# A change to a kernel

A Trainium2 kernel in Tile for eight cores. Each change is traced through the code before it is run; then its result is given, and at the end why.

## The inputs

From the reference program:

~~~python
kernel_name = 'mk_flamingo_gated_d1_seqx_r4_92af99'
~~~

The reference program's inputs, by name, type and shape, before any split over the cores:

~~~text
x: bfloat16 [4, 512, 512]
ctx_2048: bfloat16 [4, 512, 512]
g_xattn: bfloat16 [1]
g_ffn: bfloat16 [1]
L0_xattn_Wq: bfloat16 [512, 512]
L0_xattn_bq: bfloat16 [512]
L0_xattn_Wk: bfloat16 [512, 512]
L0_xattn_bk: bfloat16 [512]
L0_xattn_Wv: bfloat16 [512, 512]
L0_xattn_bv: bfloat16 [512]
L0_xattn_Wo: bfloat16 [512, 512]
L0_xattn_bo: bfloat16 [512]
L0_ffn_weight: bfloat16 [512, 512]
L0_ffn_scale_weight: bfloat16 [512]
L0_ffn_bias: bfloat16 [512]
~~~

## The kernel

This version passes the check below.

~~~python
import concourse.bass as bass
import concourse.tile as tile
from concourse import mybir
from concourse.kernels.custom_comms.mesh import tile_mesh_allgather_device
BF = mybir.dt.bfloat16
F32 = mybir.dt.float32
ALU = mybir.AluOpType
ACTF = mybir.ActivationFunctionType
AX = mybir.AxisListType
def input_shard_spec():
    return {
        "x": (("core_a", "core_b"), "hbm", None),
        "ctx_2048": (("core_a", "core_b"), "hbm", None),
    }
def kernel(tc, ins, outs):
    nc = tc.nc
    out = outs[0]
    with (
        tc.sbuf_pool(name="const", bufs=1) as cst,
        tc.sbuf_pool(name="work", bufs=2) as wk,
        tc.psum_pool(name="ptr", bufs=2) as ptr,
        tc.psum_pool(name="pmm", bufs=4) as pmm,
        tc.psum_pool(name="pres", bufs=2) as pres,
    ):
        x_flat = ins["x"][:, :, :].flatten_outer_dims().rearrange("(t p) d -> p t d", p=128)
        c_flat = ins["ctx_2048"][:, :, :].flatten_outer_dims().rearrange("(t p) d -> p t d", p=128)
        ctx = cst.tile([128, 2, 512], BF, name="ctx")
        xs = cst.tile([128, 2, 512], BF, name="xs")
        nc.sync.dma_start(out=ctx[:], in_=c_flat)
        wn = {}
        def load_w(key):
            w = cst.tile([128, 4, 512], BF, name="wn_" + key)
            nc.sync.dma_start(out=w[:], in_=ins[key][:, :].rearrange("(c p) i -> p c i", p=128))
            wn[key] = w
        load_w("L0_xattn_Wk")
        nc.sync.dma_start(out=xs[:], in_=x_flat)
        load_w("L0_xattn_Wq")
        load_w("L0_xattn_Wv")
        load_w("L0_xattn_Wo")
        load_w("L0_ffn_weight")
        gg = cst.tile([128, 2], BF, name="gg")
        nc.gpsimd.dma_start(out=gg[:, 0:1], in_=ins["g_xattn"][:].unsqueeze(0).broadcast_to([128, 1]))
        nc.gpsimd.dma_start(out=gg[:, 1:2], in_=ins["g_ffn"][:].unsqueeze(0).broadcast_to([128, 1]))
        bias = cst.tile([128, 5, 512], BF, name="bias")
        braw = cst.tile([1, 5, 512], BF, name="braw")
        scr = cst.tile([4, 128], BF, name="scr")
        nc.gpsimd.dma_start(out=scr[:], in_=ins["L0_ffn_scale_weight"][:].rearrange("(c p) -> c p", p=128))
        for i, k in enumerate(["L0_xattn_bk", "L0_xattn_bq", "L0_xattn_bv", "L0_xattn_bo", "L0_ffn_bias"]):
            nc.gpsimd.dma_start(out=braw[:, i, :], in_=ins[k][:].unsqueeze(0))
        ident = cst.tile([128, 128], BF, name="ident")
        nc.gpsimd.memset(ident[:], 0.0)
        nc.gpsimd.affine_select(out=ident[:], in_=ident[:], compare_op=ALU.not_equal, fill=1.0,
                                base=0, pattern=[[-1, 128]], channel_multiplier=1)
        negid = cst.tile([128, 128], BF, name="negid")
        nc.vector.tensor_scalar(negid[:], ident[:], -1.0, None, op0=ALU.mult)
        ones_row = cst.tile([128, 128], BF, name="ones_row")
        nc.vector.memset(ones_row[:], 0.0)
        nc.vector.memset(ones_row[0:1, :], 1.0)
        nc.vector.memset(bias[:], 0.0)
        blk1 = cst.tile([128, 128], BF, name="blk1")
        nc.vector.memset(blk1[:], 0.0)
        for r in range(4):
            nc.vector.memset(blk1[32 * r:32 * r + 32, 32 * r:32 * r + 32], 1.0)
        mL = cst.tile([128, 4, 2, 16], BF, name="mL")
        mR = cst.tile([128, 16, 2, 16], BF, name="mR")
        nc.gpsimd.memset(mL[:], 0.0)
        nc.gpsimd.affine_select(out=mL[:], in_=mL[:], compare_op=ALU.not_equal, fill=1.0,
                                base=0, pattern=[[0, 4], [-1, 2], [0, 16]], channel_multiplier=1)
        nc.gpsimd.memset(mR[:], 0.0)
        nc.gpsimd.affine_select(out=mR[:], in_=mR[:], compare_op=ALU.not_equal, fill=-1e30,
                                base=-1, pattern=[[0, 16], [1, 2], [0, 16]], channel_multiplier=1)
        mhalf = cst.tile([128, 2], F32, name="mhalf")
        nc.gpsimd.memset(mhalf[:], -0.5)
        tg = cst.tile([128, 2], F32, name="tg")
        nc.scalar.activation(tg[:], gg[:], ACTF.Tanh)
        nc.vector.tensor_copy(bias[0:1, 0:3, :], braw[:, 0:3, :])
        nc.vector.tensor_scalar(bias[0:1, 3, :], braw[:, 3, :], tg[0:1, 0:1], None, op0=ALU.mult)
        nc.vector.tensor_scalar(bias[0:1, 4, :], braw[:, 4, :], tg[0:1, 1:2], None, op0=ALU.mult)
        scp = ptr.tile([128, 4], BF, name="tr", tag="tr")
        nc.tensor.transpose(scp[:], scr[:], ident[0:4, 0:4])
        sc = cst.tile([128, 4], F32, name="sc")
        nc.vector.tensor_scalar(sc[:], scp[:], tg[:, 1:2], None, op0=ALU.mult)
        def evac(eng, o, i):
            if eng == "a":
                nc.scalar.copy(o, i)
            else:
                nc.vector.tensor_copy(o, i)
        def transpose_w(src, engs, name):
            dst = cst.tile([128, 4, 512], BF, name=name)
            for half in range(2):
                ps = ptr.tile([128, 2, 4, 128], BF, name="tr", tag="tr")
                for a in range(2):
                    ic = half * 2 + a
                    for oc in range(4):
                        nc.tensor.transpose(ps[:, a, oc, :], src[:, oc, ic * 128:(ic + 1) * 128], ident[:])
                evac(engs[half], dst[:, 2 * half:2 * half + 2, :], ps[:].rearrange("p a c o -> p a (c o)"))
            return dst
        def transpose_act(src, eng, name):
            dst = wk.tile([128, 4, 128], BF, name=name, tag=name)
            ps = ptr.tile([128, 4, 128], BF, name="tr", tag="tr")
            for c in range(4):
                nc.tensor.transpose(ps[:, c, :], src[:, c * 128:(c + 1) * 128], ident[:])
            evac(eng, dst[:], ps[:])
            return dst
        def layernorm(src, dst):
            st = wk.tile([128, 6], F32, name="st", tag="st")
            mv = wk.tile([128, 2], F32, name="mv", tag="mv")
            ve = wk.tile([128, 1], F32, name="ve", tag="ve")
            rs = wk.tile([128, 1], F32, name="rs", tag="rs")
            nc.vector.bn_stats(st[:], src)
            nc.vector.bn_aggr(mv[:], st[:])
            nc.vector.tensor_scalar(ve[:], mv[:, 1:2], 1e-5, None, op0=ALU.add)
            nc.gpsimd.tensor_tensor(rs[:], ve[:], mhalf[:, 0:1], op=ALU.pow)
            nc.vector.tensor_scalar(dst, src, mv[:, 0:1], rs[:], op0=ALU.subtract, op1=ALU.mult)
        def project(actT, wT, bi, name):
            ps = pmm.tile([128, 512], F32, name="mm", tag="mm")
            nc.tensor.matmul(ps[:], ones_row[:], bias[:, bi, :], start=True, stop=False)
            for c in range(4):
                nc.tensor.matmul(ps[:], actT[:, c, :], wT[:, c, :], start=False, stop=c == 3)
            nat = wk.tile([128, 512], BF, name=name, tag=name)
            nc.scalar.copy(nat[:], ps[:])
            return nat
        def to_heads(nat, name):
            o = wk.tile([128, 32, 16], BF, name=name, tag=name)
            nc.vector.transpose(o[:].rearrange("p t h -> p h t"), nat[:].rearrange("p (h d) -> p h d", d=32))
            return o
        cT = [transpose_act(ctx[:, t, :], "a", "cT") for t in range(2)]
        wkT = transpose_w(wn["L0_xattn_Wk"], "av", "wkT")
        kT = [to_heads(project(cT[t], wkT, 0, "kn"), "kT") for t in range(2)]
        xT = []
        for t in range(2):
            xn = wk.tile([128, 512], BF, name="xn", tag="xn")
            layernorm(xs[:, t, :], xn[:])
            xT.append(transpose_act(xn, "a", "xT"))
        wqT = transpose_w(wn["L0_xattn_Wq"], "av", "wqT")
        qT = [to_heads(project(xT[t], wqT, 1, "qn"), "qT") for t in range(2)]
        wvT = transpose_w(wn["L0_xattn_Wv"], "av", "wvT")
        vP = []
        for t in range(2):
            vt = to_heads(project(cT[t], wvT, 2, "vn"), "vt")
            v2 = wk.tile([128, 16, 32], BF, name="v2", tag="v2")
            nc.vector.transpose(v2[:], vt[:].rearrange("p (a t) h -> p a (t h)", t=2))
            vP.append(v2)
        for oc in range(4):
            nc.gpsimd.tensor_scalar(wn["L0_ffn_weight"][:, oc, :], wn["L0_ffn_weight"][:, oc, :],
                                    sc[:, oc:oc + 1], 1.0, op0=ALU.mult, op1=ALU.mult)
        at = []
        for t in range(2):
            q = qT[t][:].rearrange("p t h -> p (t h)")
            k = kT[t][:].rearrange("p t h -> p (t h)")
            s = pmm.tile([128, 16, 32], F32, name="mm", tag="mm")
            sf = s[:].rearrange("p a c -> p (a c)")
            nc.tensor.matmul(sf, mL[:].rearrange("p r t h -> p (r t h)"), mR[:].rearrange("p a t g -> p (a t g)"),
                             start=True, stop=True, skip_group_check=True)
            for p in range(16):
                for r in range(4):
                    rr = slice(32 * r, 32 * r + 32)
                    cc = slice(32 * p, 32 * p + 32)
                    nc.tensor.matmul(s[rr, p, :], q[rr, cc], k[rr, cc], start=False, stop=True,
                                     skip_group_check=True)
            mx = wk.tile([128, 16], BF, name="mx", tag="mx")
            nc.vector.tensor_reduce(mx[:], s[:], axis=AX.X, op=ALU.max)
            nc.tensor.matmul(s[:], negid[:], mx[:].unsqueeze(2).broadcast_to([128, 16, 32]), start=False, stop=True,
                             skip_group_check=True)
            pr = wk.tile([128, 512], BF, name="pr", tag="pr")
            nc.scalar.activation(pr[:], sf, ACTF.Exp)
            pT = wk.tile([128, 512], BF, name="pT", tag="pT")
            nc.vector.transpose(pT[:], pr[:])
            sm = pmm.tile([128, 512], F32, name="mm", tag="mm")
            nc.tensor.matmul(sm[:], blk1[:], pT[:], start=True, stop=True)
            rc = wk.tile([128, 512], F32, name="rc", tag="rc")
            nc.vector.reciprocal(rc[:], sm[:])
            pv = pmm.tile([128, 512], F32, name="mm", tag="mm")
            for p in range(16):
                for r in range(4):
                    rr = slice(32 * r, 32 * r + 32)
                    cc = slice(32 * p, 32 * p + 32)
                    nc.tensor.matmul(pv[rr, cc], vP[t][rr, p, :], pT[rr, cc], start=True, stop=True,
                                     skip_group_check=True)
            o = wk.tile([128, 16, 32], BF, name="o", tag="o")
            nc.vector.scalar_tensor_tensor(
                out=o[:].rearrange("p h t -> p t h"), in0=pv[:].rearrange("p (t h) -> p t h", h=16),
                scalar=tg[:, 0:1], in1=rc[:].rearrange("p (t h) -> p t h", h=16),
                op0=ALU.mult, op1=ALU.mult)
            an = wk.tile([128, 512], BF, name="an", tag="an")
            nc.vector.transpose(an[:], o[:].rearrange("p h t -> p (h t)"))
            at.append(transpose_act(an, "a", "aT"))
        woT = transpose_w(wn["L0_xattn_Wo"], "av", "woT")
        wfT = transpose_w(wn["L0_ffn_weight"], "av", "wfT")
        for t in range(2):
            res = pres.tile([128, 512], F32, name="res", tag="res")
            nc.tensor.matmul(res[:], ident[:], xs[:, t, :], start=True, stop=False, skip_group_check=True)
            nc.tensor.matmul(res[:], ones_row[:], bias[:, 3, :], start=False, stop=False, skip_group_check=True)
            for c in range(4):
                nc.tensor.matmul(res[:], at[t][:, c, :], woT[:, c, :], start=False, stop=c == 3, skip_group_check=True)
            xn2 = wk.tile([128, 512], BF, name="xn2", tag="xn2")
            layernorm(res[:], xn2[:])
            x2T = transpose_act(xn2, "a", "x2T")
            nc.tensor.matmul(res[:], ones_row[:], bias[:, 4, :], start=False, stop=False, skip_group_check=True)
            for c in range(4):
                nc.tensor.matmul(res[:], x2T[:, c, :], wfT[:, c, :], start=False, stop=c == 3, skip_group_check=True)
            y = wk.tile([128, 512], BF, name="y", tag="y")
            nc.scalar.copy(y[:], res[:])
            every = cst.tile([128, 8, 512], BF, name="every%d" % t)
            tile_mesh_allgather_device(tc, every[:], y[:], "R p f -> S p R f",
                                       replica_groups=[list(range(8))])
            ov = out[:, :, :].flatten_outer_dims().rearrange("(r t p) f -> t p r f", r=8, t=2)
            nc.sync.dma_start(out=ov[t], in_=every[:])
~~~

## The check

Each version is built for the chip and then run in the instruction-level simulator with its race detector on. The run must end, and the outputs must be finite and agree with the reference within bounds. A version can fail by a data race, a semaphore race, a deadlock, NaN or inf, wrong values, a read of memory that it has not written, or a refusal by the build. The simulator fills memory that was never written with NaN and refuses most reads of bytes that still belong to an earlier tile. Tile gives a tile its slot at its first write; tiles of one tag take their slots in the order in which the code first writes them, while other ready work may be reordered; a deadlock over slots is found when the kernel is built.

## Change 1, to the kernel above

~~~diff
--- before.py
+++ after.py
@@ -1,16 +1,24 @@
 import concourse.bass as bass
 import concourse.tile as tile
 from concourse import mybir
-from concourse.kernels.custom_comms.mesh import tile_mesh_allgather_device
+from concourse.replica_groups import get_cc_xor_peer_info
 BF = mybir.dt.bfloat16
 F32 = mybir.dt.float32
 ALU = mybir.AluOpType
 ACTF = mybir.ActivationFunctionType
 AX = mybir.AxisListType
+GROUP = [list(range(8))]
 def input_shard_spec():
+    rows = (("core_a", "core_b", "hbm"), None)
     return {
         "x": (("core_a", "core_b"), "hbm", None),
         "ctx_2048": (("core_a", "core_b"), "hbm", None),
+        "L0_xattn_Wq": rows,
+        "L0_xattn_Wk": rows,
+        "L0_xattn_Wv": rows,
+        "L0_xattn_Wo": rows,
+        "L0_ffn_weight": rows,
+        "L0_ffn_scale_weight": (("core_a", "core_b", "hbm"),),
     }
 def kernel(tc, ins, outs):
     nc = tc.nc
@@ -26,183 +34,217 @@
         c_flat = ins["ctx_2048"][:, :, :].flatten_outer_dims().rearrange("(t p) d -> p t d", p=128)
         ctx = cst.tile([128, 2, 512], BF, name="ctx")
         xs = cst.tile([128, 2, 512], BF, name="xs")
-        nc.sync.dma_start(out=ctx[:], in_=c_flat)
-        wn = {}
-        def load_w(key):
-            w = cst.tile([128, 4, 512], BF, name="wn_" + key)
-            nc.sync.dma_start(out=w[:], in_=ins[key][:, :].rearrange("(c p) i -> p c i", p=128))
-            wn[key] = w
-        load_w("L0_xattn_Wk")
-        nc.sync.dma_start(out=xs[:], in_=x_flat)
-        load_w("L0_xattn_Wq")
-        load_w("L0_xattn_Wv")
-        load_w("L0_xattn_Wo")
-        load_w("L0_ffn_weight")
+        wkq = cst.tile([128, 512], BF, name="wkq")
+        wof = cst.tile([128, 512], BF, name="wof")
+        wv = cst.tile([64, 512], BF, name="wv")
         gg = cst.tile([128, 2], BF, name="gg")
-        nc.gpsimd.dma_start(out=gg[:, 0:1], in_=ins["g_xattn"][:].unsqueeze(0).broadcast_to([128, 1]))
-        nc.gpsimd.dma_start(out=gg[:, 1:2], in_=ins["g_ffn"][:].unsqueeze(0).broadcast_to([128, 1]))
-        bias = cst.tile([128, 5, 512], BF, name="bias")
-        braw = cst.tile([1, 5, 512], BF, name="braw")
-        scr = cst.tile([4, 128], BF, name="scr")
-        nc.gpsimd.dma_start(out=scr[:], in_=ins["L0_ffn_scale_weight"][:].rearrange("(c p) -> c p", p=128))
-        for i, k in enumerate(["L0_xattn_bk", "L0_xattn_bq", "L0_xattn_bv", "L0_xattn_bo", "L0_ffn_bias"]):
-            nc.gpsimd.dma_start(out=braw[:, i, :], in_=ins[k][:].unsqueeze(0))
-        ident = cst.tile([128, 128], BF, name="ident")
-        nc.gpsimd.memset(ident[:], 0.0)
-        nc.gpsimd.affine_select(out=ident[:], in_=ident[:], compare_op=ALU.not_equal, fill=1.0,
-                                base=0, pattern=[[-1, 128]], channel_multiplier=1)
-        negid = cst.tile([128, 128], BF, name="negid")
-        nc.vector.tensor_scalar(negid[:], ident[:], -1.0, None, op0=ALU.mult)
-        ones_row = cst.tile([128, 128], BF, name="ones_row")
-        nc.vector.memset(ones_row[:], 0.0)
-        nc.vector.memset(ones_row[0:1, :], 1.0)
-        nc.vector.memset(bias[:], 0.0)
-        blk1 = cst.tile([128, 128], BF, name="blk1")
-        nc.vector.memset(blk1[:], 0.0)
-        for r in range(4):
-            nc.vector.memset(blk1[32 * r:32 * r + 32, 32 * r:32 * r + 32], 1.0)
-        mL = cst.tile([128, 4, 2, 16], BF, name="mL")
-        mR = cst.tile([128, 16, 2, 16], BF, name="mR")
-        nc.gpsimd.memset(mL[:], 0.0)
-        nc.gpsimd.affine_select(out=mL[:], in_=mL[:], compare_op=ALU.not_equal, fill=1.0,
-                                base=0, pattern=[[0, 4], [-1, 2], [0, 16]], channel_multiplier=1)
-        nc.gpsimd.memset(mR[:], 0.0)
-        nc.gpsimd.affine_select(out=mR[:], in_=mR[:], compare_op=ALU.not_equal, fill=-1e30,
-                                base=-1, pattern=[[0, 16], [1, 2], [0, 16]], channel_multiplier=1)
-        mhalf = cst.tile([128, 2], F32, name="mhalf")
-        nc.gpsimd.memset(mhalf[:], -0.5)
-        tg = cst.tile([128, 2], F32, name="tg")
-        nc.scalar.activation(tg[:], gg[:], ACTF.Tanh)
-        nc.vector.tensor_copy(bias[0:1, 0:3, :], braw[:, 0:3, :])
-        nc.vector.tensor_scalar(bias[0:1, 3, :], braw[:, 3, :], tg[0:1, 0:1], None, op0=ALU.mult)
-        nc.vector.tensor_scalar(bias[0:1, 4, :], braw[:, 4, :], tg[0:1, 1:2], None, op0=ALU.mult)
-        scp = ptr.tile([128, 4], BF, name="tr", tag="tr")
-        nc.tensor.transpose(scp[:], scr[:], ident[0:4, 0:4])
-        sc = cst.tile([128, 4], F32, name="sc")
-        nc.vector.tensor_scalar(sc[:], scp[:], tg[:, 1:2], None, op0=ALU.mult)
-        def evac(eng, o, i):
-            if eng == "a":
-                nc.scalar.copy(o, i)
-            else:
-                nc.vector.tensor_copy(o, i)
-        def transpose_w(src, engs, name):
-            dst = cst.tile([128, 4, 512], BF, name=name)
-            for half in range(2):
-                ps = ptr.tile([128, 2, 4, 128], BF, name="tr", tag="tr")
-                for a in range(2):
-                    ic = half * 2 + a
-                    for oc in range(4):
-                        nc.tensor.transpose(ps[:, a, oc, :], src[:, oc, ic * 128:(ic + 1) * 128], ident[:])
-                evac(engs[half], dst[:, 2 * half:2 * half + 2, :], ps[:].rearrange("p a c o -> p a (c o)"))
-            return dst
-        def transpose_act(src, eng, name):
-            dst = wk.tile([128, 4, 128], BF, name=name, tag=name)
-            ps = ptr.tile([128, 4, 128], BF, name="tr", tag="tr")
-            for c in range(4):
-                nc.tensor.transpose(ps[:, c, :], src[:, c * 128:(c + 1) * 128], ident[:])
-            evac(eng, dst[:], ps[:])
-            return dst
-        def layernorm(src, dst):
-            st = wk.tile([128, 6], F32, name="st", tag="st")
-            mv = wk.tile([128, 2], F32, name="mv", tag="mv")
-            ve = wk.tile([128, 1], F32, name="ve", tag="ve")
-            rs = wk.tile([128, 1], F32, name="rs", tag="rs")
-            nc.vector.bn_stats(st[:], src)
-            nc.vector.bn_aggr(mv[:], st[:])
-            nc.vector.tensor_scalar(ve[:], mv[:, 1:2], 1e-5, None, op0=ALU.add)
-            nc.gpsimd.tensor_tensor(rs[:], ve[:], mhalf[:, 0:1], op=ALU.pow)
-            nc.vector.tensor_scalar(dst, src, mv[:, 0:1], rs[:], op0=ALU.subtract, op1=ALU.mult)
-        def project(actT, wT, bi, name):
-            ps = pmm.tile([128, 512], F32, name="mm", tag="mm")
-            nc.tensor.matmul(ps[:], ones_row[:], bias[:, bi, :], start=True, stop=False)
-            for c in range(4):
-                nc.tensor.matmul(ps[:], actT[:, c, :], wT[:, c, :], start=False, stop=c == 3)
-            nat = wk.tile([128, 512], BF, name=name, tag=name)
-            nc.scalar.copy(nat[:], ps[:])
-            return nat
-        def to_heads(nat, name):
-            o = wk.tile([128, 32, 16], BF, name=name, tag=name)
-            nc.vector.transpose(o[:].rearrange("p t h -> p h t"), nat[:].rearrange("p (h d) -> p h d", d=32))
-            return o
-        cT = [transpose_act(ctx[:, t, :], "a", "cT") for t in range(2)]
-        wkT = transpose_w(wn["L0_xattn_Wk"], "av", "wkT")
-        kT = [to_heads(project(cT[t], wkT, 0, "kn"), "kT") for t in range(2)]
-        xT = []
-        for t in range(2):
-            xn = wk.tile([128, 512], BF, name="xn", tag="xn")
-            layernorm(xs[:, t, :], xn[:])
-            xT.append(transpose_act(xn, "a", "xT"))
-        wqT = transpose_w(wn["L0_xattn_Wq"], "av", "wqT")
-        qT = [to_heads(project(xT[t], wqT, 1, "qn"), "qT") for t in range(2)]
-        wvT = transpose_w(wn["L0_xattn_Wv"], "av", "wvT")
-        vP = []
-        for t in range(2):
-            vt = to_heads(project(cT[t], wvT, 2, "vn"), "vt")
-            v2 = wk.tile([128, 16, 32], BF, name="v2", tag="v2")
-            nc.vector.transpose(v2[:], vt[:].rearrange("p (a t) h -> p a (t h)", t=2))
-            vP.append(v2)
-        for oc in range(4):
-            nc.gpsimd.tensor_scalar(wn["L0_ffn_weight"][:, oc, :], wn["L0_ffn_weight"][:, oc, :],
-                                    sc[:, oc:oc + 1], 1.0, op0=ALU.mult, op1=ALU.mult)
-        at = []
-        for t in range(2):
-            q = qT[t][:].rearrange("p t h -> p (t h)")
-            k = kT[t][:].rearrange("p t h -> p (t h)")
-            s = pmm.tile([128, 16, 32], F32, name="mm", tag="mm")
-            sf = s[:].rearrange("p a c -> p (a c)")
-            nc.tensor.matmul(sf, mL[:].rearrange("p r t h -> p (r t h)"), mR[:].rearrange("p a t g -> p (a t g)"),
-                             start=True, stop=True, skip_group_check=True)
-            for p in range(16):
-                for r in range(4):
-                    rr = slice(32 * r, 32 * r + 32)
-                    cc = slice(32 * p, 32 * p + 32)
-                    nc.tensor.matmul(s[rr, p, :], q[rr, cc], k[rr, cc], start=False, stop=True,
+        scr = cst.tile([128, 1], BF, name="scr")
+        bias = cst.tile([128, 512], BF, name="bias")
+        wT = {k: cst.tile([128, 8, 256], BF, name="wT_" + k) for k in "kqvof"}
+        recv = [cst.tile([128, 7, 512], BF, name="recv%d" % t) for t in range(2)]
+        shared = [wT[k][:] for k in "kqvof"] + [r[:] for r in recv]
+        with tc.collective(replica_groups=GROUP, shared_outs=shared, sems=7) as cc:
+            nc.sync.dma_start(out=wkq[0:64, :], in_=ins["L0_xattn_Wk"][:, :])
+            nc.sync.dma_start(out=wkq[64:128, :], in_=ins["L0_xattn_Wq"][:, :])
+            nc.scalar.dma_start(out=gg[:, 0:1], in_=ins["g_xattn"][:].unsqueeze(0).broadcast_to([128, 1]))
+            nc.scalar.dma_start(out=gg[:, 1:2], in_=ins["g_ffn"][:].unsqueeze(0).broadcast_to([128, 1]))
+            nc.sync.dma_start(out=ctx[:], in_=c_flat)
+            nc.sync.dma_start(out=wv[:], in_=ins["L0_xattn_Wv"][:, :])
+            nc.sync.dma_start(out=xs[:], in_=x_flat)
+            nc.sync.dma_start(out=wof[0:64, :], in_=ins["L0_xattn_Wo"][:, :])
+            nc.sync.dma_start(out=wof[64:128, :], in_=ins["L0_ffn_weight"][:, :])
+            ident = cst.tile([128, 128], BF, name="ident")
+            nc.gpsimd.memset(ident[:], 0.0)
+            nc.gpsimd.affine_select(out=ident[:], in_=ident[:], compare_op=ALU.not_equal, fill=1.0,
+                                    base=0, pattern=[[-1, 128]], channel_multiplier=1)
+            nc.vector.memset(bias[:], 0.0)
+            nc.vector.memset(scr[0:64, :], 1.0)
+            nc.scalar.dma_start(out=scr[64:128, :], in_=ins["L0_ffn_scale_weight"][:].unsqueeze(1))
+            for i, k in enumerate(["L0_xattn_bk", "L0_xattn_bq", "L0_xattn_bv", "L0_xattn_bo", "L0_ffn_bias"]):
+                nc.scalar.dma_start(out=bias[i:i + 1, :], in_=ins[k][:].unsqueeze(0))
+            negid = cst.tile([128, 128], BF, name="negid")
+            nc.vector.tensor_scalar(negid[:], ident[:], -1.0, None, op0=ALU.mult)
+            blk1 = cst.tile([128, 128], BF, name="blk1")
+            nc.vector.memset(blk1[:], 0.0)
+            for r in range(4):
+                nc.vector.memset(blk1[32 * r:32 * r + 32, 32 * r:32 * r + 32], 1.0)
+            mL = cst.tile([128, 4, 2, 16], BF, name="mL")
+            mR = cst.tile([128, 16, 2, 16], BF, name="mR")
+            nc.vector.memset(mL[:], 0.0)
+            nc.vector.memset(mR[:], 0.0)
+            nc.gpsimd.affine_select(out=mL[:], in_=mL[:], compare_op=ALU.not_equal, fill=1.0,
+                                    base=0, pattern=[[0, 4], [-1, 2], [0, 16]], channel_multiplier=1)
+            nc.gpsimd.affine_select(out=mR[:], in_=mR[:], compare_op=ALU.not_equal, fill=-1e30,
+                                    base=-1, pattern=[[0, 16], [1, 2], [0, 16]], channel_multiplier=1)
+            mhalf = cst.tile([128, 1], F32, name="mhalf")
+            nc.vector.memset(mhalf[:], -0.5)
+            tg = cst.tile([128, 2], F32, name="tg")
+            nc.scalar.activation(tg[:], gg[:], ACTF.Tanh)
+            lnd = cst.tile([128, 1], F32, name="lnd")
+            nc.vector.memset(lnd[:], 1.0)
+            nc.scalar.activation(lnd[:], lnd[:], ACTF.Ln)
+            gsel = cst.tile([128, 2], BF, name="gsel")
+            nc.vector.tensor_mul(gsel[:], ident[:, 3:5], tg[:])
+            sc = cst.tile([128, 1], F32, name="sc")
+            nc.vector.tensor_mul(sc[0:64, :], scr[0:64, :], tg[0:64, 0:1])
+            nc.vector.tensor_mul(sc[64:128, :], scr[64:128, :], tg[64:128, 1:2])
+            def share(k, sem, ps, eng):
+                src = cst.tile([128, 4, 64], BF, name="ws_" + k)
+                if eng == "a":
+                    nc.scalar.copy(src[:], ps)
+                else:
+                    nc.vector.tensor_copy(src[:], ps)
+                n = cc.remote_dma_broadcast_einops(wT[k][:], src[:].rearrange("p c o -> p (c o)"), remote_sem=sem,
+                                                   repeat="R p f -> S p R f")
+                return n
+            def tr4(src, rows):
+                ps = ptr.tile([128, 4, 128], BF, name="tr", tag="tr")
+                for c in range(4):
+                    nc.tensor.transpose(ps[:, c, 0:rows], src[:, c * 128:(c + 1) * 128], ident[0:rows, 0:rows])
+                return ps
+            ps = tr4(wkq, 128)
+            nk = share("k", cc.sems[0], ps[:, :, 0:64], "v")
+            nq = share("q", cc.sems[1], ps[:, :, 64:128], "v")
+            ps = tr4(wv, 64)
+            nv = share("v", cc.sems[2], ps[:, :, 0:64], "v")
+            wofs = cst.tile([128, 512], BF, name="wofs")
+            nc.vector.tensor_scalar(wofs[:], wof[:], sc[:], None, op0=ALU.mult)
+            ps = tr4(wofs, 128)
+            no = share("o", cc.sems[3], ps[:, :, 0:64], "v")
+            nf = share("f", cc.sems[4], ps[:, :, 64:128], "v")
+            for i, (k, n) in enumerate(zip("kqvof", (nk, nq, nv, no, nf))):
+                cc.wait_inc(cc.sems[i], n, acquire=[wT[k][:]])
+            def wap(k, c):
+                return wT[k][:].rearrange("p r (c o) -> p r c o", c=4)[:, :, c, :]
+            def transpose_act(src, eng, name):
+                dst = wk.tile([128, 4, 128], BF, name=name, tag=name)
+                ps = tr4(src, 128)
+                if eng == "a":
+                    nc.scalar.copy(dst[:], ps[:])
+                else:
+                    nc.vector.tensor_copy(dst[:], ps[:])
+                return dst
+            def stats(src):
+                st = wk.tile([128, 6], F32, name="st", tag="st")
+                mv = wk.tile([128, 2], F32, name="mv", tag="mv")
+                rs = wk.tile([128, 1], F32, name="rs", tag="rs")
+                nc.vector.bn_stats(st[:], src)
+                nc.vector.bn_aggr(mv[:], st[:])
+                ve = wk.tile([128, 1], F32, name="ve", tag="ve")
+                nc.vector.tensor_scalar(ve[:], mv[:, 1:2], 1e-5, None, op0=ALU.add)
+                nc.gpsimd.tensor_tensor(rs[:], ve[:], mhalf[:], op=ALU.pow)
+                return mv, rs
+            def bias_mm(ps, i, stop=False):
+                sel = ident[:, i:i + 1] if i < 3 else gsel[:, i - 3:i - 2]
+                nc.tensor.matmul(ps, sel.broadcast_to([128, 128]), bias[:], start=i < 3, stop=stop,
+                                 skip_group_check=True)
+            def project(actT, k, bi, name):
+                ps = pmm.tile([128, 512], F32, name="mm", tag="mm")
+                bias_mm(ps[:], bi)
+                for c in range(4):
+                    nc.tensor.matmul(ps[:], actT[:, c, :], wap(k, c), start=False, stop=c == 3, skip_group_check=True)
+                nat = wk.tile([128, 512], BF, name=name, tag=name)
+                nc.scalar.copy(nat[:], ps[:])
+                return nat
+            def to_heads(nat, name):
+                o = wk.tile([128, 32, 16], BF, name=name, tag=name)
+                nc.vector.transpose(o[:].rearrange("p t h -> p h t"), nat[:].rearrange("p (h d) -> p h d", d=32))
+                return o
+            cT = [transpose_act(ctx[:, t, :], "a", "cT") for t in range(2)]
+            xT = []
+            for t in range(2):
+                mv, rs = stats(xs[:, t, :])
+                xn = wk.tile([128, 512], BF, name="xn", tag="xn")
+                nc.gpsimd.tensor_scalar(xn[:], xs[:, t, :], mv[:, 0:1], rs[:], op0=ALU.subtract, op1=ALU.mult)
+                xT.append(transpose_act(xn, "a", "xT"))
+            kT = [to_heads(project(cT[t], "k", 0, "kn"), "kT") for t in range(2)]
+            qT = [to_heads(project(xT[t], "q", 1, "qn"), "qT") for t in range(2)]
+            vP = []
+            for t in range(2):
+                vt = to_heads(project(cT[t], "v", 2, "vn"), "vt")
+                v2 = wk.tile([128, 16, 32], BF, name="v2", tag="v2")
+                nc.vector.transpose(v2[:], vt[:].rearrange("p (a t) h -> p a (t h)", t=2))
+                vP.append(v2)
+            at = []
+            for t in range(2):
+                q = qT[t][:].rearrange("p t h -> p (t h)")
+                k = kT[t][:].rearrange("p t h -> p (t h)")
+                s = pmm.tile([128, 16, 32], F32, name="mm", tag="mm")
+                sf = s[:].rearrange("p a c -> p (a c)")
+                nc.tensor.matmul(sf, mL[:].rearrange("p r t h -> p (r t h)"), mR[:].rearrange("p a t g -> p (a t g)"),
+                                 start=True, stop=True, skip_group_check=True)
+                for p in range(16):
+                    for r in range(4):
+                        rr = slice(32 * r, 32 * r + 32)
+                        cl = slice(32 * p, 32 * p + 32)
+                        nc.tensor.matmul(s[rr, p, :], q[rr, cl], k[rr, cl], start=False, stop=True,
+                                         skip_group_check=True)
+                mx = wk.tile([128, 16], BF, name="mx", tag="mx")
+                nc.vector.tensor_reduce(mx[:], s[:], axis=AX.X, op=ALU.max)
+                nc.tensor.matmul(s[:], negid[:], mx[:].unsqueeze(2).broadcast_to([128, 16, 32]), start=False,
+                                 stop=True, skip_group_check=True)
+                pr = wk.tile([128, 512], BF, name="pr", tag="pr")
+                nc.scalar.activation(pr[:], sf, ACTF.Exp)
+                pT = wk.tile([128, 512], BF, name="pT", tag="pT")
+                nc.vector.transpose(pT[:], pr[:])
+                sm = pmm.tile([128, 512], F32, name="mm", tag="mm")
+                nc.tensor.matmul(sm[:], blk1[:], pT[:], start=True, stop=True)
+                ls = wk.tile([128, 512], F32, name="ls", tag="ls")
+                nc.scalar.activation(ls[:], sm[:], ACTF.Ln)
+                rc = wk.tile([128, 512], F32, name="rc", tag="rc")
+                nc.scalar.activation(rc[:], ls[:], ACTF.Exp, scale=-1.0)
+                pv = pmm.tile([128, 512], F32, name="mm", tag="mm")
+                for p in range(16):
+                    for r in range(4):
+                        rr = slice(32 * r, 32 * r + 32)
+                        cl = slice(32 * p, 32 * p + 32)
+                        nc.tensor.matmul(pv[rr, cl], vP[t][rr, p, :], pT[rr, cl], start=True, stop=True,
+                                         skip_group_check=True)
+                o = wk.tile([128, 16, 32], BF, name="o", tag="o")
+                nc.vector.tensor_mul(o[:].rearrange("p h t -> p t h"), pv[:].rearrange("p (t h) -> p t h", h=16),
+                                     rc[:].rearrange("p (t h) -> p t h", h=16))
+                ap = pmm.tile([128, 4, 128], F32, name="mm", tag="mm")
+                for kk in range(4):
+                    for r in range(4):
+                        h4 = (r + kk) % 4
+                        rr = slice(32 * r, 32 * r + 32)
+                        hh = slice(32 * h4, 32 * h4 + 32)
+                        nc.tensor.matmul(ap[hh, :, rr], ident[rr, rr], o[rr, h4::4, :], start=True, stop=True,
+                                         skip_group_check=True)
+                aT = wk.tile([128, 4, 128], BF, name="aT", tag="aT")
+                nc.scalar.copy(aT[:], ap[:])
+                at.append(aT)
+            ov = out[:, :, :].flatten_outer_dims().rearrange("(r t p) f -> t p r f", r=8, t=2)
+            for t in range(2):
+                res = pres.tile([128, 512], F32, name="res", tag="res")
+                nc.tensor.matmul(res[:], ident[:], xs[:, t, :], start=True, stop=False, skip_group_check=True)
+                bias_mm(res[:], 3)
+                for c in range(4):
+                    nc.tensor.matmul(res[:], at[t][:, c, :], wap("o", c), start=False, stop=c == 3,
                                      skip_group_check=True)
-            mx = wk.tile([128, 16], BF, name="mx", tag="mx")
-            nc.vector.tensor_reduce(mx[:], s[:], axis=AX.X, op=ALU.max)
-            nc.tensor.matmul(s[:], negid[:], mx[:].unsqueeze(2).broadcast_to([128, 16, 32]), start=False, stop=True,
-                             skip_group_check=True)
-            pr = wk.tile([128, 512], BF, name="pr", tag="pr")
-            nc.scalar.activation(pr[:], sf, ACTF.Exp)
-            pT = wk.tile([128, 512], BF, name="pT", tag="pT")
-            nc.vector.transpose(pT[:], pr[:])
-            sm = pmm.tile([128, 512], F32, name="mm", tag="mm")
-            nc.tensor.matmul(sm[:], blk1[:], pT[:], start=True, stop=True)
-            rc = wk.tile([128, 512], F32, name="rc", tag="rc")
-            nc.vector.reciprocal(rc[:], sm[:])
-            pv = pmm.tile([128, 512], F32, name="mm", tag="mm")
-            for p in range(16):
-                for r in range(4):
-                    rr = slice(32 * r, 32 * r + 32)
-                    cc = slice(32 * p, 32 * p + 32)
-                    nc.tensor.matmul(pv[rr, cc], vP[t][rr, p, :], pT[rr, cc], start=True, stop=True,
+                mv, rs = stats(res[:])
+                nm = wk.tile([128, 1], F32, name="nm", tag="nm")
+                nc.vector.tensor_scalar(nm[:], mv[:, 0:1], rs[:], -1.0, op0=ALU.mult, op1=ALU.mult)
+                xn2 = wk.tile([128, 512], BF, name="xn2", tag="xn2")
+                nc.scalar.activation(xn2[:], res[:], ACTF.Identity, bias=nm[:], scale=rs[:])
+                x2T = transpose_act(xn2, "a", "x2T")
+                bias_mm(res[:], 4)
+                for c in range(4):
+                    nc.tensor.matmul(res[:], x2T[:, c, :], wap("f", c), start=False, stop=c == 3,
                                      skip_group_check=True)
-            o = wk.tile([128, 16, 32], BF, name="o", tag="o")
-            nc.vector.scalar_tensor_tensor(
-                out=o[:].rearrange("p h t -> p t h"), in0=pv[:].rearrange("p (t h) -> p t h", h=16),
-                scalar=tg[:, 0:1], in1=rc[:].rearrange("p (t h) -> p t h", h=16),
-                op0=ALU.mult, op1=ALU.mult)
-            an = wk.tile([128, 512], BF, name="an", tag="an")
-            nc.vector.transpose(an[:], o[:].rearrange("p h t -> p (h t)"))
-            at.append(transpose_act(an, "a", "aT"))
-        woT = transpose_w(wn["L0_xattn_Wo"], "av", "woT")
-        wfT = transpose_w(wn["L0_ffn_weight"], "av", "wfT")
-        for t in range(2):
-            res = pres.tile([128, 512], F32, name="res", tag="res")
-            nc.tensor.matmul(res[:], ident[:], xs[:, t, :], start=True, stop=False, skip_group_check=True)
-            nc.tensor.matmul(res[:], ones_row[:], bias[:, 3, :], start=False, stop=False, skip_group_check=True)
-            for c in range(4):
-                nc.tensor.matmul(res[:], at[t][:, c, :], woT[:, c, :], start=False, stop=c == 3, skip_group_check=True)
-            xn2 = wk.tile([128, 512], BF, name="xn2", tag="xn2")
-            layernorm(res[:], xn2[:])
-            x2T = transpose_act(xn2, "a", "x2T")
-            nc.tensor.matmul(res[:], ones_row[:], bias[:, 4, :], start=False, stop=False, skip_group_check=True)
-            for c in range(4):
-                nc.tensor.matmul(res[:], x2T[:, c, :], wfT[:, c, :], start=False, stop=c == 3, skip_group_check=True)
-            y = wk.tile([128, 512], BF, name="y", tag="y")
-            nc.scalar.copy(y[:], res[:])
-            every = cst.tile([128, 8, 512], BF, name="every%d" % t)
-            tile_mesh_allgather_device(tc, every[:], y[:], "R p f -> S p R f",
-                                       replica_groups=[list(range(8))])
-            ov = out[:, :, :].flatten_outer_dims().rearrange("(r t p) f -> t p r f", r=8, t=2)
-            nc.sync.dma_start(out=ov[t], in_=every[:])
+                y = wk.tile([128, 512], BF, name="y", tag="y")
+                nc.scalar.copy(y[:], res[:])
+                for arm in tc.SwitchCoreId([mybir.EngineType.Pool, mybir.EngineType.SP]):
+                    rank = arm.logical % 8
+                    if rank:
+                        peer = get_cc_xor_peer_info(arm.logical, rank, node_id_4=arm.node_id_4)
+                        cc.remote_dma(recv[t][:, rank - 1, :], y[:], remote_sem=cc.sems[5 + t], pid=peer.peer_pid,
+                                      routing_id=peer.peer_routing_id, dma_engine_mask=peer.peer_dma_mask)
+                    else:
+                        total = 0
+                        for r in range(1, 8):
+                            peer = get_cc_xor_peer_info(arm.logical + r, r, node_id_4=arm.node_id_4)
+                            total += bin(peer.peer_dma_mask).count("1")
+                        cc.wait_inc(cc.sems[5 + t], total, acquire=[recv[t][:]])
+                        nc.sync.dma_start(out=ov[t][:, 0, :], in_=y[:])
+                        nc.sync.dma_start(out=ov[t][:, 1:8, :], in_=recv[t][:])
~~~

### Trace

1. The diff, hunk by hunk.
   - Imports: the mesh gather goes and `get_cc_xor_peer_info` arrives. Five weights and the scale are sharded on rows over eight cores.
   - Loads: `wkq`, `wof` (two 64-row halves each), `wv` [64,512], `scr` [128,1], `bias` [128,512].
   - Shared tiles `wT` (5 × [128,8,256]) and `recv` (2 × [128,7,512]), under a collective with `sems=7`.
   - Transpose then broadcast: `tr4`, `share`, `wait_inc` on sems 0..4.
   - Compute: `bias_mm`, `wap`, normalisation partly on Pool and ACT, reciprocal by Ln and Exp, gates folded into weights, and `ap` in place of two transposes.
   - Exit: non-zero ranks send `y`; rank 0 waits on sems 5 and 6 and writes `out`.

2. Do the row shards have the right shape and order? 512/8 = 64 rows. `wkq[0:64]` gets Wk and `wkq[64:128]` gets Wq, so every partition is written. The order is core_a, core_b, hbm. The output view `(r t p) f` with r=8 puts x's shards, split by (core_a, core_b) and then hbm, in that same order, and the passing gather filled it by group rank. Rank r therefore holds weight rows 64r to 64r+63.

3. The transposes. `tr4(wkq,128)` writes `ps[:, c, 0:128]`, c=0..3: 1024 bytes, one bank. `tr4(wv,64)` writes columns 0..63 of each c, and `share` reads only `0:64`, so nothing unwritten is read. The Trainium skill's warning on 2-byte transposes (pairs filling a word, odd counts landing elsewhere) does not bite: runs are 64 or 128 long and start on 4-byte boundaries. Identity slices are [64,64] and [128,128], matching the input partitions.

4. The gathered layout. `src` is [128,(c o)] = [128,256]; slot R of `wT` receives rank R's copy. `wap(k,c)` is [128,8,64], element (p,r,o) = W[64r+o, 128c+p]. Against `actT[:, c, :]`, whose partition p is feature 128c+p, the result column is 64r+o: x·Wᵀ. The moving shape is 3-D against a 2-D `ps[:]`, both 512 columns. Whether the builder demands equal ranks is not shown; the element counts agree.

5. Does each wait cover its increments? `n` from `share` is paired by `zip("kqvof", ...)` with sems 0..4, one semaphore per weight, and `acquire` names the tile the matmuls read. Every send of a weight precedes every `wait_inc` on sems 0..4 in code, and none of these sends depends on one of those waits: their data come from local DMAs and local compute. There is no cycle across cores here. The body of `remote_dma_broadcast_einops` is not printed, so its count cannot be checked.

6. Bias by selector. `sel = ident[:, i:i+1]` broadcast to [128,128] gives out[m,n] = Σ ident[k,i]·bias[k,n] = bias[i,n]. Rows 5..127 are zeroed by `nc.vector.memset(bias[:], 0.0)`, which precedes the five row loads, so no NaN enters the sum. For i=3, `gsel[:,0]` is ident column 3 times tg[:,0]: only partition 3 is non-zero, equal to tanh(g_xattn). i=4 uses column 4 and tg[:,1]. `start=i < 3` starts the bank in `project`; in `res` the ident·xs matmul starts it and 3 and 4 accumulate. Correct.

7. Gates. `sc[0:64]` = 1·tanh(g_xattn), `sc[64:128]` = scale·tanh(g_ffn); both operands of each `tensor_mul` start in the same quadrant. `scr` is filled by memset below 64 and by the [64,1] load above. `wofs` scales rows, which are output features, as the old code did for the ffn weight. The old `scalar=tg[:, 0:1]` on `o` is linear and passes through Wo, so nothing is gated twice.

8. The reciprocal. `ls = Ln(sm)`, `rc = Exp(-ls)` = 1/sm. Does Ln see zero or inf? The row maximum was subtracted (bf16-rounded), so the largest term is near 1 and `sm` is positive and at most a few tens. The mask gives exp(-1e30)=0 only for the other parity. The result is finite, and ScalarE table error is far below bf16 rounding.

9. Is `ap` the same as the old path? Old: an[32r+i, 32h+j] = o[32r+j, h, i], then aT[32h4+j, c, 32r+i] = o[32r+j, 4c+h4, i]. New: `ap[hh, :, rr]` with ident[rr,rr] gives ap[32h4+m, a, 32r+n] = o[32r+m, h4+4a, n]. They are identical. At kk=0, r=0 uses quadrant 0 and r=3 quadrant 3; at kk=1, r=0 uses 1 and r=3 uses 0; at kk=3, r=3 uses 2. All 16 blocks are filled. Each write starts with `start=True`, and nothing accumulates, so bit clearing by a later start harms no data.

10. A hazard in the same place: kk=0, r=1 and kk=1, r=0 both write quadrant 1 of one bank, from different row tiles, three matmuls apart. The Trainium skill's PSUM page reports that two TensorE writes from different row tiles into one bank × quadrant can collide. The passing `s` and `pv` loops pair row tile r with quadrant r only, so this is new. The four in flight inside one kk are on distinct quadrants. Matmuls also start and complete in program order, according to the TensorE page, and all are on one queue. Whether the race detector models overlap between row tiles is not printed. This stays open as the main chance of B.

11. Slots and space. `mm` has 4 slots and each t writes s, sm, pv, ap: exactly 4, each freed by its reader before t=1 needs it. `tr` 2 + `mm` 4 + `res` 2 = 8 banks. Paired tags (`cT`, `xT`, `kT`, `qT`, `v2`, `aT`) hold two live tiles in two slots. SBUF: wT 20 KiB, recv 14 KiB, the rest small.

12. Engines. The `xn` op on Pool reads only SBUF. `xn2` on ACT reads PSUM with [128,1] scale `rs` and bias `nm` = -mean·rs, giving (res-mean)·rs. The `o` multiply has one PSUM input. No DMA touches PSUM, and plain DMAs without a cast run on SP and ACT queues.

13. The exit. For rank 5, `get_cc_xor_peer_info(5, 5)` names 5 xor 5 = 0, slot 4; rank 7 fills slot 6, rank 1 slot 0. On rank 0, `total` sums the bits of the masks for (1,1)..(7,7), the same calls the senders make. Sems 5 and 6 separate the two t, as do the two `recv` tiles, so no increment of t=1 can meet t=0's wait. `ov[t][:, 1:8, :]` takes slot r-1 as rank r and `[:, 0, :]` takes the local `y`. Only rank 0 writes `out`; whether other cores' copies are compared is not printed.

14. Names. `cc` is now the collective, and the old slice `cc` became `cl`, so it is not shadowed. `k` rebound in the attention loop is harmless: `wap("o", c)` takes a literal.

15. Weighing: algebra, slots and semaphore counts all close. The riskiest new access is rank 0's read of `recv`, closed by `cc.wait_inc(cc.sems[5 + t], total, acquire=[recv[t][:]])`. Residual doubts are the row-tile overlap in `ap`, output on one rank, and the unseen collective calls. The forecast is a pass.

Verdict before the run: it passes the check (chance of passing: 69 in 100).

### Result

The version failed with a data race.

~~~text
concourse.bass_interp.WorkerRaceCondition: Worker process crashed during simulation: 1 (exit code 1), 2 (exit code 1), 3 (exit code 1), 4 (exit code 1), 5 (exit code 1), 6 (exit code 1), 7 (exit code 1), 8 (exit code 1)
Worker 1 raised bass_rust.PsumBankConflict: PSUM bank conflict (core 0): PE WRITE(mm_474) and the earlier PE WRITE(mm_474) both use PSUM bank 5, partitions 32-63, and nothing orders them: the earlier instruction is PE instruction #390 and engine PE is only synchronized with PE instructions through #386. PSUM collision: two Tensor Engine matmuls from different row tiles (stationary operands at SBUF partitions 32 and 0, tiling mode 32x32) write the same PSUM bank quadrant (partitions 32-63 and 32-63) without ordering. The PE array runs different row tiles of one tiling mode concurrently; on trn2 [cut]
Prior Instruction I-476 :  PE Matmult out=[dt.float32@mm_474_set+16416:[[512, 32], [128, 4], [1, 32]]] in=[dt.bfloat16@o_472_set+16416:[[512, 32], [128, 4], [1, 32]], dt.bfloat16@ident_136_set+4128:[[128, 32], [1, 32]]] start_tensor_calc=True stop_tensor_calc=True tile_size=(32, 32) tile_position=(32, 32) ldweights=False  layer=timed_kernel
Current Instruction I-479 :  PE Matmult out=[dt.float32@mm_474_set+16384:[[512, 32], [128, 4], [1, 32]]] in=[dt.bfloat16@o_472_set+32:[[512, 32], [128, 4], [1, 32]], dt.bfloat16@ident_136_set:[[128, 32], [1, 32]]] start_tensor_calc=True stop_tensor_calc=True tile_size=(32, 32) tile_position=(0, 32) ldweights=False  layer=timed_kernel
Prior Instruction Traceback:
File "kernel.py", line 212, in kernel
nc.tensor.matmul(ap[hh, :, rr], ident[rr, rr], o[rr, h4::4, :], start=True, stop=True,
~~~

## Trying a fix

Step 10 found it. The prior I-476 is kk=0, r=1, tile position (32, 32); the current I-479, PE #390, is kk=1, r=0, position (0, 32). Both write mm_474, bank 5, partitions 32-63. All `ap` matmuls into one quadrant need one row tile.

~~~diff
--- before.py
+++ after.py
@@ -210,5 +210,5 @@
                         rr = slice(32 * r, 32 * r + 32)
                         hh = slice(32 * h4, 32 * h4 + 32)
-                        nc.tensor.matmul(ap[hh, :, rr], ident[rr, rr], o[rr, h4::4, :], start=True, stop=True,
+                        nc.tensor.matmul(ap[hh, :, rr], ident[:, rr], o[:, h4::4, :], start=True, stop=True,
                                          skip_group_check=True)
                 aT = wk.tile([128, 4, 128], BF, name="aT", tag="aT")
~~~

All 128 rows of `ident[:, rr]` select o[32r+m, h4+4a, n] and add finite values times zero, so `ap` is unchanged. Every matmul then uses row position 0, and column tiles write disjoint quadrants. `s` and `pv` already pair r with quadrant r. No slot is added. The risks are whether 128x32 tiles build at partition 96, and hidden faults at the exit: the `peer_dma_mask` bit total and output on rank 0 only. Chance of passing: 77 in 100.

The patched version passed the check.

The pass confirms that the detector finds no unordered pair once all `ap` matmuls read 128 rows, and that 128x32 tiles build at partition 96; the patched version was not run on a chip. The patch cures the fault and gives up overlap between row tiles. "I-479, PE #390" is false: #390 is the earlier write, I-476. "need one row tile" is too strong: a wait or a PSUM tile per row tile would also do.

## Why change 1 failed

The rule is the PSUM page's and the message's: different row tiles of one tiling mode may not write one bank × quadrant unordered. Queue order on PE does not count. Before the change the PE transposes in `transpose_act` used all 128 rows, and in `s` and `pv` the slice `rr` fixes row tile and quadrant together. A chip can be expected to fail too: the PSUM page measured error 1004 at four or more fp32 columns per matmul, and each `ap` write has 128. This kernel on a chip: not run.

The trace in hindsight. Step 10 found the place and the right pair, then played it down with "Matmuls also start and complete in program order" and "Whether the race detector models overlap between row tiles is not printed". It let program order on one queue count as a possible ordering of these writes.

The PSUM page it had just invoked denies that for different row tiles and leaves the synchronization to software. The printed loop puts no wait between consecutive kk, and the two intervening matmuls in other row tiles give none. The formula `(r + kk) % 4` sends all four row tiles to every quadrant whatever the schedule, so step 15 should have ranked it first instead of calling it a residual doubt. The patched version keeps that formula and passes, because its operands leave a single row tile.

The PE-order sentence comes from the TensorE page and was stretched beyond what it settles.

To carry over. When a change packs matmuls smaller than the array (32 or 64 rows), list row tile (operand start partition) and output quadrant for each one, and check whether two different row tiles of one tiling mode write one bank × quadrant with no wait or explicit drain between; PE program order does not settle that case.
